# A change to a kernel

A Trainium2 kernel in raw Bass. Each change is traced through the code before it is run; then its result is given, and at the end why.

## The inputs

From the reference program:

~~~python
kernel_name = 'mk_conv_preact_d2_conv_nhwc768_r4_aff2fd'
~~~

The reference program's inputs, by name, type and shape:

~~~text
x: float32 [1, 16, 16, 192]
L0_conv_wq: float32 [192, 192]
L0_conv_bq: float32 [192]
L0_conv_wk: float32 [192, 192]
L0_conv_bk: float32 [192]
L0_conv_wv: float32 [192, 192]
L0_conv_bv: float32 [192]
L0_conv_wo: float32 [192, 192]
L0_conv_bo: float32 [192]
L0_conv_rel_pos_h: float32 [31, 16]
L0_conv_rel_pos_w: float32 [31, 16]
L1_conv_W_qkv: float32 [576, 192]
L1_conv_b_qkv: float32 [576]
L1_conv_A_q: float32 [4, 192]
L1_conv_B_q: float32 [192, 4]
L1_conv_A_v: float32 [4, 192]
L1_conv_B_v: float32 [192, 4]
L1_conv_rel_h: float32 [31, 16]
L1_conv_rel_w: float32 [31, 16]
L1_conv_W_proj: float32 [192, 192]
L1_conv_b_proj: float32 [192]
~~~

## The kernel

This version passes the check below.

~~~python
from contextlib import ExitStack
import concourse.bass as bass
from concourse import mybir
F32 = mybir.dt.float32
F32R = mybir.dt.float32r
ALU = mybir.AluOpType
ACT = mybir.ActivationFunctionType
AX = mybir.AxisListType
LAYERS = 2
P = 128
HW = 16
T = HW * HW
TT = T // P
C = 192
CH = 96
NC = C // CH
NH = 12
D = C // NH
G4 = 4
NG = NH // G4
PAIRS = NH // 2
GROUP = C // 32
R = 2 * HW - 1
RANK = 4
EPS = 1e-5
SCALE = [float(D) ** 0.5, float(D) ** -0.5]
LORA_SCALE = 1.0 / RANK
VW = 32
def attention_layers(nc, x, w_in0, w_out0, w_in1, w_out1, lora, rel, out):
    ctx = ExitStack()
    with ctx:
        def sb(name, shape, dt=F32):
            return ctx.enter_context(nc.sbuf_tensor(name, shape, dt))
        def sem(name):
            return ctx.enter_context(nc.semaphore(name))
        ident = sb("ident", [P, P])
        ident_r = sb("ident_r", [P, P], F32R)
        busy = sb("busy", [P, P], mybir.dt.bfloat16)
        group = sb("group", [CH, CH])
        member = sb("member", [CH, GROUP])
        warm = sb("warm", [1, 1])
        pow_exp = sb("pow_exp", [CH, NC])
        onehot = sb("onehot", [P, HW, HW])
        head_mask = sb("head_mask", [P, G4])
        pick_q = sb("pick_q", [P, G4, 64], F32R)
        pick_k = sb("pick_k", [P, G4, 64], F32R)
        pick_rh = sb("pick_rh", [P, G4, 64], F32R)
        pick_rl = sb("pick_rl", [P, G4, 64], F32R)
        win = [sb(f"win{l}", [CH + 1, NC, 3 * C]) for l in range(LAYERS)]
        wout = [sb(f"wout{l}", [P, 2, C]) for l in range(LAYERS)]
        lora_ab = sb("lora_ab", [RANK, 4, C])
        lora_rows = sb("lora_rows", [P, 4, C])
        rel_raw = sb("rel_raw", [P, LAYERS, 2 * R])
        rel_s = sb("rel_s", [P, LAYERS, 2, R])
        wide_hi = sb("wide_hi", [P, LAYERS, R], F32R)
        wide_lo = sb("wide_lo", [P, LAYERS, R], F32R)
        step = sb("step", [P, LAYERS, HW, HW])
        step_hi = sb("step_hi", [P, LAYERS, HW, HW], F32R)
        step_lo = sb("step_lo", [P, LAYERS, HW, HW], F32R)
        table_h = [sb(f"table_h{l}", [P, 2, HW, HW, G4], F32R) for l in range(LAYERS)]
        table_w = [sb(f"table_w{l}", [P, 2, R, G4], F32R) for l in range(LAYERS)]
        xt = [sb(f"xt{l}", [CH, NC, T]) for l in range(LAYERS)]
        stats = sb("stats", [CH, LAYERS, NC, 6])
        spread = sb("spread", [CH, NC, GROUP, 6])
        eps_records = sb("eps_records", [CH, NC, GROUP, 6])
        mv = sb("mv", [CH, LAYERS, NC, 2])
        rstd = sb("rstd", [CH, LAYERS, NC])
        xn = sb("xn", [CH + 1, NC, T])
        zq = sb("zq", [P, NG, T], F32R)
        zk = sb("zk", [P, NG, T], F32R)
        va = sb("va", [P, TT, NH, VW])
        rr_hi = sb("rr_hi", [P, NG, T], F32R)
        rr_lo = sb("rr_lo", [P, NG, T], F32R)
        qs = sb("qs", [P, NH, T], F32R)
        ks = sb("ks", [P, NH, T], F32R)
        nm = sb("nm", [P, PAIRS, 2, TT])
        nmhl = sb("nmhl", [P, PAIRS, 2, TT, 2], F32R)
        pt = sb("pt", [P, PAIRS, 2, TT, T])
        ot = sb("ot", [P, NG, T])
        rinv = sb("rinv", [P, NG, TT, G4])
        on = sb("on", [P, TT, C])
        ont = sb("ont", [P, 2, T])
        res = sb("res", [P, TT, C])
        ps = ctx.enter_context(nc.psum_tensor("ps", [P, 8, 512], F32))
        ld_x, ld_rel, ld_lora, stored = (sem(n) for n in ("ld_x", "ld_rel", "ld_lora", "stored"))
        ld_win = [sem(f"ld_win{l}") for l in range(LAYERS)]
        ld_wout = [sem(f"ld_wout{l}") for l in range(LAYERS)]
        zeroed, made_ident, made_group, made_ones, made_va, key_rows_sb = (sem(n) for n in (
            "zeroed", "made_ident", "made_group", "made_ones", "made_va", "key_rows_sb"))
        made_member, made_mask, made_pick = (sem(n) for n in ("made_member", "made_mask", "made_pick"))
        pick_zero, made_keys, made_ident_r, made_busy = (sem(n) for n in (
            "pick_zero", "made_keys", "made_ident_r", "made_busy"))
        (gn_ps, qk_ps, v_ps, rel_ps, k_ps, q_ps, r_ps, s_ps, st_ps, nmt_ps, o_ps, oq_ps, ont_ps,
         y_ps, lora_ps) = (sem(n) for n in (
            "gn_ps", "qk_ps", "v_ps", "rel_ps", "k_ps", "q_ps", "r_ps", "s_ps", "st_ps", "nmt_ps",
            "o_ps", "oq_ps", "ont_ps", "y_ps", "lora_ps"))
        (warmed, xt_sb, rels_sb, z_hi, rr_hi_sb, moved_act, nmt_sb, p_sb, ont_sb,
         ot_act, res_act) = (sem(n) for n in (
            "warmed", "xt_sb", "rels_sb", "z_hi", "rr_hi_sb", "moved_act", "nmt_sb", "p_sb",
            "ont_sb", "ot_act", "res_act"))
        (step_sb, parts_hi, parts_lo, wide_sb, pool_parts, tab_h, tab_w, bn, spread_sb, mv_sb, xn_sb, z_lo, v_sb, rr_lo_sb, moved_dve,
         max_sb, nm_hi, nm_lo, ot_sb, ri_sb, on_sb, wl_sb, res_dve) = (sem(n) for n in (
            "step_sb", "parts_hi", "parts_lo", "wide_sb", "pool_parts", "tab_h", "tab_w", "bn", "spread_sb", "mv_sb", "xn_sb", "z_lo", "v_sb",
            "rr_lo_sb", "moved_dve", "max_sb", "nm_hi", "nm_lo", "ot_sb", "ri_sb", "on_sb",
            "wl_sb", "res_dve"))
        rstd_sb = sem("rstd_sb")
        lora_zero, lora_sb = sem("lora_zero"), sem("lora_sb")
        X_BANK = [6, 7]
        GN_BANK = 4
        V_BANK = 3
        REL_BANK = 4
        K_BANK, Q_BANK, R_BANK = [1, 0, 0], [0, 1, 1], [2, 6, 2]
        S_BANK = [4, 5]
        ST_BANK = [6, 0]
        O_BANK, NM_BANK = [2, 2, 5], 3
        ONT_BANK = [3, 2]
        Y_BANK = 6
        LORA_BANK = [2, 3]
        ACT_MOVES = [("q", 0, 0), ("k", 0, 0), ("k", 1, 0), ("q", 1, 0), ("r", 0, 0), ("q", 1, 1),
                     ("r", 1, 0), ("r", 1, 1), ("k", 2, 0), ("k", 2, 1), ("q", 2, 0), ("r", 2, 0)]
        DVE_MOVES = [("q", 0, 1), ("k", 0, 1), ("k", 1, 1), ("r", 0, 1), ("q", 2, 1), ("r", 2, 1)]
        BUSY_AT_START = 33
        BUSY_BEFORE_RECORDS, BUSY_BEFORE_QK = [0, 8], [18, 2]
        ON_ROWS = [P, C - P]
        REL_ORDER = [(1, 0), (1, 1), (0, 0), (0, 1)]
        out_tokens = out.rearrange("b h w c -> (b h w) c").rearrange("(t p) c -> p t c", p=P)
        block = ctx.enter_context(nc.Block())
        @block.sync
        def _(sp):
            sp.dma_start(xt[0][:, :, :], x.rearrange("(k p) t -> p k t", p=CH)).then_inc(ld_x, 16)
            for l, (w_in, w_out) in enumerate(((w_in0, w_out0), (w_in1, w_out1))):
                for ic in range(NC):
                    sp.dma_start(win[l][0:CH, ic, :], w_in[ic * CH:(ic + 1) * CH, :]).then_inc(ld_win[l], 16)
                sp.dma_start(win[l][CH:CH + 1, 0, :], w_in[C:C + 1, :]).then_inc(ld_win[l], 16)
                if l == 0:
                    sp.dma_start(rel_raw[:, :, :], rel).then_inc(ld_rel, 16)
                    sp.dma_start(lora_ab[:, :, :], lora).then_inc(ld_lora, 16)
                sp.dma_start(wout[l][:, 0, :], w_out[0:P, :]).then_inc(ld_wout[l], 16)
                sp.dma_start(wout[l][0:C - P, 1, :], w_out[P:C, :]).then_inc(ld_wout[l], 16)
                sp.dma_start(wout[l][C - P:C - P + 1, 1, :], w_out[C:C + 1, :]).then_inc(ld_wout[l], 16)
            sp.wait_ge(res_act, 1)
            sp.wait_ge(res_dve, 1)
            sp.dma_start(out_tokens, res[:, :, :]).then_inc(stored, 16)
            sp.wait_ge(stored, 16)
        def by_heads(part, columns):
            return part.unsqueeze(2).to_broadcast([P, columns, G4])
        def head_columns(columns):
            return head_mask[:, :].unsqueeze(1).to_broadcast([P, columns, G4])
        def rel_src(which, half):
            v = ps[0:64, REL_BANK + 2 * which + half, 0:8 * NG * HW]
            if which == 0:
                return v.rearrange("p (h g w) -> p g h w", g=NG, w=HW)
            return v.rearrange("p (w g h) -> p g h w", g=NG, h=HW)
        def rel_dst(tile, which, half):
            v = tile[64 * which:64 * which + 64, :, :].rearrange("p g (h w) -> p g h w", w=HW)
            return v[:, :, 8 * half:8 * half + 8, :] if which == 0 else v[:, :, :, 8 * half:8 * half + 8]
        def chunk_rows(which, g):
            m = 64 * (g + NG * which)
            return ps[m % P:m % P + 64, m // P, 0:T]
        def move_args(l, move):
            kind, g, odd = move
            bank, tile, r, done = {"k": (K_BANK, ks, 0, k_ps), "q": (Q_BANK, qs, 0, q_ps),
                                   "r": (R_BANK, qs, 64, r_ps)}[kind]
            return (tile[r:r + 64, G4 * g + odd:G4 * g + odd + 3:2, :],
                    ps[64 * odd:64 * odd + 64, bank[g], :].rearrange("p (u t) -> p u t", t=T),
                    done, NG * l + g + 1)
        def key_onehots(n):
            return ks[64:P, 3 * n:3 * n + 3, :]
        onehots = onehot[64:P, :, :].rearrange("p a b -> p (a b)").unsqueeze(1).to_broadcast([64, 3, T])
        @block.gpsimd
        def _(pool):
            def inverse_deviation(l):
                pool.wait_ge(mv_sb, NC * l + NC)
                pool.tensor_tensor(rstd[:, l, :], mv[:, l, :, 1], pow_exp[:, :],
                                   ALU.pow).then_inc(rstd_sb, 1)
            pool.memset(ident[:, :], 0.0).then_inc(zeroed, 1)
            pool.wait_ge(zeroed, 1)
            pool.affine_select(out=ident[:, :], in_=ident[:, :], compare_op=ALU.not_equal, fill=1.0,
                               base=0, pattern=[[-1, P]], channel_multiplier=1).then_inc(made_ident, 1)
            pool.memset(group[:, :], 1.0).then_inc(zeroed, 1)
            pool.wait_ge(zeroed, 2)
            gv = group[:, :].rearrange("p (g k) -> p g k", k=GROUP)
            pool.affine_select(out=gv, in_=gv, compare_op=ALU.is_ge, fill=0.0, base=0,
                               pattern=[[-GROUP, CH // GROUP], [0, GROUP]],
                               channel_multiplier=1).then_inc(zeroed, 1)
            pool.wait_ge(zeroed, 3)
            pool.affine_select(out=gv, in_=gv, compare_op=ALU.is_ge, fill=0.0, base=GROUP - 1,
                               pattern=[[GROUP, CH // GROUP], [0, GROUP]],
                               channel_multiplier=-1).then_inc(made_group, 1)
            pool.memset(pow_exp[:, :], -0.5).then_inc(zeroed, 1)
            for n, (row, steps, first) in enumerate(((66, [-1, 0], 1), (81, [0, -1], 0),
                                                     (97, [-1, 0], 1), (112, [0, -1], 0))):
                pool.wait_ge(key_rows_sb, 2 + n)
                pool.affine_select(out=onehot[:, first:, :], in_=onehot[:, first:, :], compare_op=ALU.not_equal,
                                   fill=1.0, base=-row,
                                   pattern=[[steps[0], HW - first], [steps[1], HW]],
                                   channel_multiplier=1).then_inc(key_rows_sb, 1)
            inverse_deviation(0)
            pool.wait_ge(xn_sb, NC)
            def split_steps(l):
                pool.wait_ge(step_sb, 1)
                pool.tensor_copy(step_hi[:, l, :, :], step[:, l, :, :]).then_inc(pool_parts, 1)
                pool.tensor_copy(wide_hi[:, l, :], rel_s[:, l, 1, :]).then_inc(pool_parts, 1)
                pool.wait_ge(pool_parts, 2)
                pool.tensor_tensor(step_lo[:, l, :, :], step[:, l, :, :], step_hi[:, l, :, :].bitcast(F32),
                                   ALU.subtract).then_inc(pool_parts, 1)
                pool.tensor_tensor(wide_lo[:, l, :], rel_s[:, l, 1, :], wide_hi[:, l, :].bitcast(F32),
                                   ALU.subtract).then_inc(pool_parts, 1)
                pool.wait_ge(pool_parts, 4)
            def spread_steps(l, part):
                pool.tensor_tensor(table_h[l][:, part, :, :, :].rearrange("p i k j -> p (i k) j"),
                                   by_heads((step_hi, step_lo)[part][:, l, :, :].rearrange("p i k -> p (i k)").bitcast(F32),
                                            HW * HW),
                                   head_columns(HW * HW), ALU.mult).then_inc(tab_h, 1)
            def spread_wide(l, part):
                pool.tensor_tensor(table_w[l][:, part, :, :],
                                   by_heads((wide_hi, wide_lo)[part][:, l, :].bitcast(F32), R),
                                   head_columns(R), ALU.mult).then_inc(tab_w, 1)
            pool.wait_ge(made_mask, 1)
            pool.wait_ge(parts_hi, 1)
            spread_steps(0, 0)
            pool.wait_ge(parts_lo, 2)
            spread_steps(0, 1)
            pool.wait_ge(tab_h, 2)
            for n in range(2, 4):
                pool.tensor_copy(key_onehots(n), onehots).then_inc(made_keys, 1)
            pool.wait_ge(made_keys, 4)
            pool.memset(va[:, :, :, D:VW], 0.0).then_inc(zeroed, 1)
            pool.wait_ge(zeroed, 5)
            pool.memset(va[:, :, :, D:D + 1], 1.0).then_inc(made_va, 1)
            pool.wait_ge(made_va, 1)
            pool.memset(lora_rows[:, :, :], 0.0).then_inc(lora_zero, 1)
            pool.wait_ge(lora_zero, 1)
            pool.wait_ge(ld_lora, 16)
            pool.tensor_copy(lora_rows[0:RANK, :, :], lora_ab[:, :, :]).then_inc(lora_sb, 1)
            pool.wait_ge(lora_sb, 1)
            def split_maxima(l, p):
                pool.wait_ge(max_sb, NH * l + 2 * p + 2)
                pool.tensor_copy(nmhl[:, p, :, :, 0], nm[:, p, :, :]).then_inc(nm_hi, 1)
                pool.wait_ge(nm_hi, PAIRS * l + p + 1)
                pool.tensor_tensor(nmhl[:, p, :, :, 1], nm[:, p, :, :], nmhl[:, p, :, :, 0].bitcast(F32),
                                   ALU.subtract).then_inc(nm_lo, 1)
            for p in range(PAIRS):
                split_maxima(0, p)
            split_steps(1)
            for part in range(2):
                spread_wide(1, part)
                spread_steps(1, part)
            pool.wait_ge(tab_w, 4)
            pool.wait_ge(tab_h, 4)
            inverse_deviation(1)
            for p in range(PAIRS):
                split_maxima(1, p)
        @block.scalar
        def _(act):
            def copy(dst, src, scale=1.0):
                return act.activation(dst, src, ACT.Copy, scale=scale)
            def layer_input():
                for ic in range(NC):
                    act.wait_ge(bn, NC + ic + 1)
                    copy(xt[1][:, ic, :], ps[0:CH, X_BANK[ic], 0:T]).then_inc(xt_sb, 1)
            act.activation(warm[:, :], nc.const_aps.scalar_like(0.0, warm[:, :]), ACT.Exp).then_inc(warmed, 1)
            act.wait_ge(made_ident, 1)
            by_head = ident[:, :].rearrange("p (s j c) -> p j s c", s=2, j=G4)
            by_pos = ident[:, :].rearrange("p (k j) -> p j k", j=G4)
            copy(ident_r[:, :], ident[:, :]).then_inc(made_ident_r, 1)
            for n in range(2):
                copy(pick_k[:, :, :].rearrange("p j (s r c) -> p r j s c", s=2, r=2)[:, n],
                     by_head).then_inc(made_pick, 1)
            for n in range(2):
                copy(pick_q[:, :, :].rearrange("p j (r s c) -> p r j s c", s=2, r=2)[:, n],
                     by_head).then_inc(made_pick, 1)
            copy(pick_rh[:, :, 2:33], by_pos[:, :, 1:32]).then_inc(made_pick, 1)
            copy(pick_rl[:, :, 33:64], by_pos[:, :, 1:32]).then_inc(made_pick, 1)
            act.wait_ge(ld_rel, 16)
            for l in range(LAYERS):
                copy(rel_s[:, l, :, :].rearrange("p s r -> p (s r)"), rel_raw[:, l, :],
                     scale=1.0 / SCALE[l]).then_inc(rels_sb, 1)
            act.wait_ge(key_rows_sb, 6)
            copy(key_onehots(0), onehots).then_inc(made_keys, 1)
            act.wait_ge(step_sb, 1)
            copy(step_hi[:, 0, :, :], step[:, 0, :, :]).then_inc(parts_hi, 1)
            act.wait_ge(rels_sb, LAYERS)
            copy(wide_hi[:, 0, :], rel_s[:, 0, 1, :]).then_inc(parts_hi, 1)
            copy(key_onehots(1), onehots).then_inc(made_keys, 1)
            def move(l, n):
                dst, src, done, count = move_args(l, ACT_MOVES[n])
                act.wait_ge(done, count)
                copy(dst, src).then_inc(moved_act, 1)
            def max_rows(l, p):
                act.wait_ge(nmt_ps, PAIRS * l + p + 1)
                copy(qs[64:66, 2 * p:2 * p + 2, :], ps[0:2, NM_BANK, :].rearrange("p (a t) -> p a t", t=T)
                     ).then_inc(nmt_sb, 1)
            def probabilities(l, p):
                act.wait_ge(st_ps, PAIRS * l + p + 1)
                act.activation(pt[:, p, :, :, :].rearrange("p a k t -> p a (k t)"),
                               ps[:, ST_BANK[p % 2]:ST_BANK[p % 2] + 2, :], ACT.Exp,
                               scale=SCALE[l]).then_inc(p_sb, 1)
            for l in range(LAYERS):
                if l == 1:
                    layer_input()
                for which in range(2):
                    for g in range(NG):
                        act.wait_ge(qk_ps, 3 * l + (64 * (g + NG * which)) // P + 1)
                        copy((zq, zk)[which][0:64, g, :], chunk_rows(which, g)).then_inc(z_hi, 1)
                move(l, 0)
                for n, (which, half) in enumerate(REL_ORDER):
                    act.wait_ge(rel_ps, 4 * l + n + 1)
                    copy(rel_dst(rr_hi, which, half), rel_src(which, half)).then_inc(rr_hi_sb, 1)
                    if n == 0:
                        move(l, 1)
                for n in range(2, 10):
                    move(l, n)
                max_rows(l, 0)
                move(l, 10)
                max_rows(l, 1)
                probabilities(l, 0)
                move(l, 11)
                for p in range(1, PAIRS):
                    if p + 1 < PAIRS:
                        max_rows(l, p + 1)
                    probabilities(l, p)
                act.wait_ge(o_ps, NG * l + 3)
                copy(ot[:, 2, :], ps[:, O_BANK[2], 0:T]).then_inc(ot_act, 1)
                for kc in range(2):
                    act.wait_ge(ont_ps, 2 * l + kc + 1)
                    copy(ont[0:ON_ROWS[kc], kc, :],
                         ps[0:ON_ROWS[kc], ONT_BANK[kc], 0:T]).then_inc(ont_sb, 1)
            act.wait_ge(y_ps, NC + 1)
            copy(res[:, 0, :], ps[:, Y_BANK, 0:C]).then_inc(res_act, 1)
        @block.vector
        def _(dve):
            dve.memset(busy[:, :], 0.0).then_inc(made_busy, 1)
            dve.memset(xn[CH:CH + 1, 0, :], 1.0).then_inc(made_ones, 1)
            dve.memset(ont[C - P:C - P + 1, 1, :], 1.0).then_inc(made_ones, 1)
            dve.memset(onehot[:, :, :], 0.0).then_inc(key_rows_sb, 1)
            dve.memset(pick_rh[:, :, 0:2].bitcast(F32), 0.0).then_inc(pick_zero, 1)
            dve.memset(pick_rh[:, :, 33:64].bitcast(F32), 0.0).then_inc(pick_zero, 1)
            dve.memset(pick_rl[:, :, 0:33].bitcast(F32), 0.0).then_inc(pick_zero, 1)
            dve.wait_ge(key_rows_sb, 1)
            dve.memset(onehot[64:66, :, :], 1.0).then_inc(key_rows_sb, 1)
            dve.wait_ge(made_ident, 1)
            dve.tensor_reduce(head_mask[:, :], ident[:, :].rearrange("p (s j c) -> p j s c", s=2, j=G4),
                              AX.XY, ALU.add).then_inc(made_mask, 1)
            dve.tensor_reduce(member[:, :], ident[0:CH, 0:CH].rearrange("p (g k) -> p k g", k=GROUP),
                              AX.X, ALU.add).then_inc(made_member, 1)
            dve.memset(eps_records[:, :, :, :], 0.0).then_inc(made_member, 1)
            dve.wait_ge(made_member, 2)
            dve.tensor_scalar(eps_records[:, :, :, 2:6:3],
                              member[:, :].unsqueeze(1).unsqueeze(3).to_broadcast([CH, NC, GROUP, 2]),
                              EPS * T / 2, None, ALU.mult).then_inc(made_member, 1)
            def move(l, n):
                dst, src, done, count = move_args(l, DVE_MOVES[n])
                dve.wait_ge(done, count)
                dve.tensor_copy(dst, src).then_inc(moved_dve, 1)
            def normalise(l, g):
                dve.wait_ge(oq_ps, NG * l + g + 1)
                q = ps[:, O_BANK[g], T:2 * T].rearrange("p (t j d) -> p t j d", t=TT, j=G4)
                dve.reciprocal(rinv[:, g, :, :], q[:, :, :, D]).then_inc(ri_sb, 1)
                dve.wait_ge(ri_sb, NG * l + g + 1)
                dve.tensor_tensor(
                    on[:, :, 64 * g:64 * g + 64].rearrange("p t (j d) -> p t j d", d=D), q[:, :, :, 0:D],
                    rinv[:, g, :, :].unsqueeze(3).to_broadcast([P, TT, G4, D]), ALU.mult).then_inc(on_sb, 1)
            def maxima(l, p):
                for a in range(2):
                    dve.wait_ge(s_ps, NH * l + 2 * p + a + 1)
                    dve.tensor_reduce(nm[:, p, a, :], ps[:, S_BANK[a], :].rearrange("p (t k) -> p t k", k=T),
                                      AX.X, ALU.max, negate=True).then_inc(max_sb, 1)
            def out_columns(l, g):
                dve.wait_ge(o_ps, NG * l + g + 1)
                dve.tensor_copy(ot[:, g, :], ps[:, O_BANK[g], 0:T]).then_inc(ot_sb, 1)
            def values(l):
                dve.wait_ge(v_ps, l + 1)
                dve.tensor_copy(va[:, :, :, 0:D], ps[:, V_BANK, 0:TT * C].rearrange("p (t h d) -> p t h d", t=TT, d=D)
                                ).then_inc(v_sb, 1)
            def lora(s):
                dve.wait_ge(ld_win[1], 48)
                dve.wait_ge(lora_ps, s + 1)
                cols = win[1][0:CH, :, 2 * s * C:(2 * s + 1) * C]
                dve.scalar_tensor_tensor(
                    out=cols, in0=ps[0:CH, LORA_BANK[s], 0:2 * C].rearrange("p (k n) -> p k n", k=NC),
                    scalar=LORA_SCALE, in1=cols, op0=ALU.mult, op1=ALU.add).then_inc(wl_sb, 1)
            for l in range(LAYERS):
                for ic in range(NC):
                    if l == 0:
                        dve.wait_ge(ld_x, 16)
                        source = xt[0][:, ic, :]
                    else:
                        dve.wait_ge(y_ps, ic + 1)
                        source = ps[0:CH, X_BANK[ic], 0:T]
                    dve.bn_stats(stats[:, l, ic, :], source).then_inc(bn, 1)
                dve.wait_ge(bn, NC * l + NC)
                dve.tensor_tensor(spread[:, :, :, :],
                                  stats[:, l, :, :].unsqueeze(2).to_broadcast([CH, NC, GROUP, 6]),
                                  member[:, :].unsqueeze(1).unsqueeze(3).to_broadcast([CH, NC, GROUP, 6]),
                                  ALU.mult).then_inc(spread_sb, 1)
                dve.wait_ge(gn_ps, l + 1)
                for ic in range(NC):
                    dve.bn_aggr(mv[:, l, ic, :], ps[0:CH, GN_BANK, 6 * GROUP * ic:6 * GROUP * (ic + 1)]
                                ).then_inc(mv_sb, 1)
                if l == 0:
                    dve.wait_ge(rels_sb, LAYERS)
                    heights = rel_s[:, :, 0, :]
                    ahead = bass.AP(heights.tensor, heights.offset, [*heights.ap[0:2], [1, HW], [1, HW]])
                    dve.tensor_tensor(step[:, :, :, :], ahead,
                                      rel_s[:, :, 0, 0:HW].unsqueeze(3).to_broadcast([P, LAYERS, HW, HW]),
                                      ALU.subtract).then_inc(step_sb, 1)
                dve.wait_ge(mv_sb, NC * l + NC)
                if l == 1:
                    lora(0)
                    dve.wait_ge(xt_sb, NC)
                dve.wait_ge(rstd_sb, l + 1)
                for ic in range(NC):
                    dve.tensor_scalar(xn[0:CH, ic, :], xt[l][:, ic, :], mv[:, l, ic, 0:1],
                                      rstd[:, l, ic:ic + 1], ALU.subtract, ALU.mult).then_inc(xn_sb, 1)
                if l == 1:
                    lora(1)
                if l == 0:
                    dve.wait_ge(parts_hi, 2)
                    dve.tensor_tensor(wide_lo[:, 0, :], rel_s[:, 0, 1, :], wide_hi[:, 0, :].bitcast(F32),
                                      ALU.subtract).then_inc(parts_lo, 1)
                    dve.wait_ge(step_sb, 1)
                    dve.tensor_tensor(step_lo[:, 0, :, :], step[:, 0, :, :], step_hi[:, 0, :, :].bitcast(F32),
                                      ALU.subtract).then_inc(parts_lo, 1)
                    dve.wait_ge(made_mask, 1)
                    dve.wait_ge(parts_lo, 1)
                    for part, half in enumerate((wide_hi, wide_lo)):
                        dve.tensor_tensor(table_w[0][:, part, :, :], by_heads(half[:, 0, :].bitcast(F32), R),
                                          head_columns(R), ALU.mult).then_inc(tab_w, 1)
                for which in range(2):
                    for g in range(NG):
                        z = (zq, zk)[which]
                        dve.wait_ge(z_hi, 6 * l + NG * which + g + 1)
                        dve.tensor_tensor(z[64:P, g, :], chunk_rows(which, g), z[0:64, g, :].bitcast(F32),
                                          ALU.subtract).then_inc(z_lo, 1)
                move(l, 0)
                for n, (which, half) in enumerate(REL_ORDER):
                    dve.wait_ge(rr_hi_sb, 4 * l + n + 1)
                    dve.tensor_tensor(rel_dst(rr_lo, which, half), rel_src(which, half),
                                      rel_dst(rr_hi, which, half).bitcast(F32),
                                      ALU.subtract).then_inc(rr_lo_sb, 1)
                    if n == 0:
                        move(l, 1)
                move(l, 2)
                move(l, 3)
                values(l)
                maxima(l, 0)
                maxima(l, 1)
                move(l, 4)
                maxima(l, 2)
                maxima(l, 3)
                move(l, 5)
                for p in range(4, PAIRS):
                    maxima(l, p)
                out_columns(l, 0)
                normalise(l, 0)
                out_columns(l, 1)
                normalise(l, 1)
                normalise(l, 2)
            dve.wait_ge(y_ps, NC + 2)
            dve.tensor_copy(res[:, 1, :], ps[:, Y_BANK + 1, 0:C]).then_inc(res_dve, 1)
        @block.tensor
        def _(pe):
            mm = pe.matmul
            def keep_busy(n, bank=5):
                for _ in range(n):
                    mm(ps[:, bank, 0:P], busy[:, :], busy[:, :], start=True, stop=True)
            pe.wait_ge(made_busy, 1)
            keep_busy(BUSY_AT_START)
            def group_records(l):
                records = ps[0:CH, GN_BANK, 0:NC * GROUP * 6]
                pe.wait_ge(made_group, 1)
                pe.wait_ge(made_member, 3)
                mm(records, group[:, :], eps_records[:, :, :, :].rearrange("p i k s -> p (i k s)"),
                   start=True, stop=False)
                pe.wait_ge(spread_sb, l + 1)
                mm(records, group[:, :], spread[:, :, :, :].rearrange("p i k s -> p (i k s)"),
                   start=False, stop=True).then_inc(gn_ps, 1)
            def moved(l, *moves):
                for engine_moves, signal in ((ACT_MOVES, moved_act), (DVE_MOVES, moved_dve)):
                    last = max((engine_moves.index(m) + 1 for m in moves if m in engine_moves), default=0)
                    if last:
                        pe.wait_ge(signal, len(engine_moves) * l + last)
            def both(kind, g):
                return (kind, g, 0), (kind, g, 1)
            def key_rows(l, g):
                if g == 0:
                    pe.wait_ge(made_pick, 2)
                    pe.wait_ge(z_lo, 6 * l + NG + 1)
                elif g == 1:
                    pe.wait_ge(z_lo, 6 * l + NG + 2)
                    moved(l, *both("q", 0))
                else:
                    pe.wait_ge(z_lo, 6 * l + NG + 3)
                    moved(l, *both("k", 1))
                for u in range(2):
                    last = mm(ps[:, K_BANK[g], u * T:(u + 1) * T],
                              pick_k[:, 2 * u:2 * u + 2, :].rearrange("p j n -> p (j n)"), zk[:, g, :],
                              start=True, stop=True)
                last.then_inc(k_ps, 1)
            def query_rows(l, g):
                if g == 0:
                    pe.wait_ge(made_pick, 6)
                    pe.wait_ge(z_lo, 6 * l + 2)
                elif g == 1:
                    moved(l, *both("k", 0))
                else:
                    moved(l, *both("q", 1))
                for u in range(2):
                    last = mm(ps[:, Q_BANK[g], u * T:(u + 1) * T],
                              pick_q[:, 2 * u:2 * u + 2, :].rearrange("p j n -> p (j n)"), zq[:, g, :],
                              start=True, stop=True)
                last.then_inc(q_ps, 1)
            def relative_rows(l, g):
                if g == 0:
                    pe.wait_ge(pick_zero, 3)
                    pe.wait_ge(z_lo, 6 * l + 6)
                elif g == 1:
                    pe.wait_ge(rr_lo_sb, 4 * l + 2)
                else:
                    moved(l, *both("r", 0))
                for part, (pick, rr, split) in enumerate(((pick_rh, rr_hi, rr_hi_sb), (pick_rl, rr_lo, rr_lo_sb))):
                    pe.wait_ge(split, 4 * l + 4)
                    for u in range(2):
                        last = mm(ps[:, R_BANK[g], u * T:(u + 1) * T],
                                  pick[:, 2 * u:2 * u + 2, :].rearrange("p j n -> p (j n)"), rr[:, g, :],
                                  start=(part == 0 and u == 0), stop=(part == 1), skip_group_check=True)
                last.then_inc(r_ps, 1)
            def scores(l, p, heads=(0, 1)):
                if p == 0:
                    pe.wait_ge(made_keys, 4)
                    pe.wait_ge(rr_lo_sb, 4 * l + 4)
                moved(l, *both("k", p // 2), *both("q", p // 2), *both("r", p // 2))
                for a in heads:
                    if p >= 1:
                        pe.wait_ge(max_sb, NH * l + 2 * p + a - 1)
                    for t in range(TT):
                        last = mm(ps[:, S_BANK[a], t * T:(t + 1) * T],
                                  qs[:, 2 * p + a, t * P:(t + 1) * P], ks[:, 2 * p + a, :],
                                  start=True, stop=True)
                    last.then_inc(s_ps, 1)
            def turn_max(l, p):
                if p == 0:
                    pe.wait_ge(made_ident_r, 1)
                    pe.wait_ge(v_sb, l + 1)
                else:
                    pe.wait_ge(nmt_sb, PAIRS * l + p)
                pe.wait_ge(nm_lo, PAIRS * l + p + 1)
                for a in range(2):
                    for t in range(TT):
                        last = mm(ps[0:2, NM_BANK, a * T + t * P:a * T + (t + 1) * P], nmhl[:, p, a, t, :],
                                  ident_r[:, :], start=True, stop=True)
                last.then_inc(nmt_ps, 1)
            def scores_t(l, p):
                if p == 0:
                    moved(l, *both("r", 1))
                elif p == 1:
                    moved(l, *both("k", 2), *both("q", 2))
                else:
                    pe.wait_ge(p_sb, PAIRS * l + p - 1)
                pe.wait_ge(nmt_sb, PAIRS * l + p + 1)
                for a in range(2):
                    for t in range(TT):
                        last = mm(ps[:, ST_BANK[p % 2] + a, t * T:(t + 1) * T],
                                  ks[:, 2 * p + a, t * P:(t + 1) * P], qs[:, 2 * p + a, :],
                                  start=True, stop=True)
                last.then_inc(st_ps, 1)
            def probs_v(l, g):
                if g == 0:
                    moved(l, *both("r", 2))
                    pe.wait_ge(v_sb, l + 1)
                    pe.wait_ge(made_va, 1)
                elif g == 1:
                    pe.wait_ge(on_sb, NG * l + 1)
                else:
                    pe.wait_ge(max_sb, NH * l + NH)
                pe.wait_ge(p_sb, PAIRS * l + 2 * g + 2)
                for t in range(TT):
                    for j in range(G4):
                        last = mm(ps[32 * j:32 * j + 32, O_BANK[g], 0:T], va[:, t, G4 * g + j, :],
                                  pt[:, 2 * g + j // 2, j % 2, t, :], start=(t == 0), stop=(t == TT - 1))
                last.then_inc(o_ps, 1)
            def turn_out(l, g):
                if g < 2:
                    pe.wait_ge(ot_sb, 2 * l + g + 1)
                else:
                    pe.wait_ge(ot_act, l + 1)
                for t in range(TT):
                    last = pe.transpose(ps[:, O_BANK[g], T + t * P:T + (t + 1) * P],
                                        ot[:, g, t * P:(t + 1) * P], ident[:, :])
                last.then_inc(oq_ps, 1)
            def turn_on(l, kc):
                pe.wait_ge(on_sb, NG * l + 2 + kc)
                for t in range(TT):
                    last = pe.transpose(ps[0:ON_ROWS[kc], ONT_BANK[kc], t * P:(t + 1) * P],
                                        on[:, t, kc * P:kc * P + ON_ROWS[kc]], ident[:, :])
                last.then_inc(ont_ps, 1)
            def residual(l, m):
                pe.wait_ge(p_sb, PAIRS * l + PAIRS - 1)
                if l == 0:
                    mm(ps[0:CH, Y_BANK + m, 0:T], ident[0:CH, 0:CH], xt[0][:, m, :], start=True,
                       stop=False, skip_group_check=True)
                else:
                    pe.wait_ge(xt_sb, NC)
                    for ic in range(NC):
                        mm(ps[:, Y_BANK + m, ic * CH:(ic + 1) * CH], xt[1][:, ic, m * P:(m + 1) * P],
                           ident[0:CH, 0:CH], start=(ic == 0), stop=False, is_transpose=True,
                           skip_group_check=True)
            def output_product(l, kc, m):
                k = ON_ROWS[kc] + kc
                if l == 0:
                    return mm(ps[0:CH, Y_BANK + m, 0:T], wout[0][0:k, kc, m * CH:(m + 1) * CH],
                              ont[0:k, kc, :], start=False, stop=(kc == 1), skip_group_check=True)
                return mm(ps[:, Y_BANK + m, 0:C], ont[0:k, kc, m * P:(m + 1) * P],
                          wout[1][0:k, kc, :], start=False, stop=(kc == 1), skip_group_check=True)
            def lora_columns(s):
                pe.wait_ge(lora_sb, 1)
                for ic in range(NC):
                    last = mm(ps[0:CH, LORA_BANK[s], ic * C:(ic + 1) * C],
                              lora_rows[:, s, ic * CH:(ic + 1) * CH], lora_rows[:, 2 + s, :],
                              start=True, stop=True)
                last.then_inc(lora_ps, 1)
            def values(l, t):
                for ic in range(NC):
                    rows = CH + 1 - ic
                    last = mm(ps[:, V_BANK, t * C:(t + 1) * C], xn[0:rows, ic, t * P:(t + 1) * P],
                              win[l][0:rows, ic, 2 * C:3 * C], start=(ic == 0 and t == 0), stop=(ic == 1), skip_group_check=True)
                if t == 1:
                    last.then_inc(v_ps, 1)
            for l in range(LAYERS):
                keep_busy(BUSY_BEFORE_RECORDS[l])
                group_records(l)
                if l == 1:
                    lora_columns(0)
                    lora_columns(1)
                keep_busy(BUSY_BEFORE_QK[l])
                pe.wait_ge(xn_sb, 2 * l + 1)
                pe.wait_ge(made_ones, 2)
                pe.wait_ge(ld_win[l], 48)
                if l == 1:
                    pe.wait_ge(wl_sb, 1)
                for ic, m in ((0, 0), (1, 0), (0, 1), (1, 1), (0, 2), (1, 2)):
                    if (ic, m) == (1, 0):
                        pe.wait_ge(xn_sb, 2 * l + 2)
                    rows = CH + 1 - ic
                    last = mm(ps[:, m, 0:T], win[l][0:rows, ic, m * P:(m + 1) * P], xn[0:rows, ic, :],
                              start=(ic == 0), stop=(ic == 1))
                    if ic == 1:
                        last.then_inc(qk_ps, 1)
                if l == 1:
                    pe.wait_ge(wl_sb, 2)
                values(l, 0)
                query_rows(l, 0)
                pe.wait_ge(z_lo, 6 * l + NG)
                pe.wait_ge(tab_w, 2 * l + 2)
                for which, half in REL_ORDER:
                    if (which, half) == (0, 0):
                        pe.wait_ge(tab_h, 2 * l + 2)
                    for i in range(8 * half, 8 * half + 8):
                        if which == 0:
                            moving = zq[:, :, i * HW:(i + 1) * HW]
                        else:
                            moving = zq[:, :, :].rearrange("p g (h w) -> p g h w", w=HW)[:, :, :, i]
                        b, c = REL_BANK + 2 * which + half, (i % 8) * NG * HW
                        for part in range(2):
                            if which == 0:
                                rows = table_h[l][:, part, HW - 1 - i, :, :]
                            else:
                                rows = table_w[l][:, part, HW - 1 - i:2 * HW - 1 - i, :]
                            last = mm(ps[0:64, b, c:c + NG * HW], rows.rearrange("p r j -> p (r j)"), moving,
                                      start=(part == 0), stop=(part == 1))
                    last.then_inc(rel_ps, 1)
                    if (which, half) == (1, 0):
                        key_rows(l, 0)
                key_rows(l, 1)
                query_rows(l, 1)
                values(l, 1)
                relative_rows(l, 0)
                relative_rows(l, 1)
                scores(l, 0)
                key_rows(l, 2)
                relative_rows(l, 2)
                scores(l, 1)
                query_rows(l, 2)
                turn_max(l, 0)
                scores(l, 2)
                scores_t(l, 0)
                turn_max(l, 1)
                scores_t(l, 1)
                scores(l, 3)
                turn_max(l, 2)
                scores_t(l, 2)
                turn_max(l, 3)
                scores(l, 4)
                scores_t(l, 3)
                probs_v(l, 0)
                scores(l, 5)
                turn_max(l, 4)
                scores_t(l, 4)
                turn_out(l, 0)
                turn_max(l, 5)
                scores_t(l, 5)
                probs_v(l, 1)
                turn_out(l, 1)
                probs_v(l, 2)
                residual(l, 0)
                turn_out(l, 2)
                turn_on(l, 0)
                residual(l, 1)
                turn_on(l, 1)
                pe.wait_ge(ld_wout[l], 48)
                pe.wait_ge(ont_sb, 2 * l + 1)
                for m in range(2):
                    output_product(l, 0, m)
                pe.wait_ge(ont_sb, 2 * l + 2)
                for m in range(2):
                    output_product(l, 1, m).then_inc(y_ps, 1)
def kernel(**inputs):
    import numpy as _np
    import concourse.bacc as _bacc
    from concourse import mybir as _mybir
    from concourse.bass_utils import run_bass_kernel_spmd as _run
    nc = _bacc.Bacc("TRN2", target_bir_lowering=False, num_devices=1)
    w = {name: _np.asarray(a) for name, a in inputs.items()}
    def with_bias(row, weights, bias):
        return _np.insert(weights, row, bias, axis=0)
    def columns(rel):
        return _np.tile(rel[::-1].T, (P // D, 1))
    packed = {
        "x": w["x"].reshape(T, C).T,
        "w_in0": with_bias(C, _np.concatenate([w[f"L0_conv_w{n}"] for n in "qkv"], axis=1),
                           _np.concatenate([w[f"L0_conv_b{n}"] for n in "qkv"])),
        "w_out0": with_bias(C, w["L0_conv_wo"], w["L0_conv_bo"]),
        "w_in1": with_bias(C, w["L1_conv_W_qkv"].T, w["L1_conv_b_qkv"]),
        "w_out1": with_bias(C, w["L1_conv_W_proj"].T, w["L1_conv_b_proj"]),
        "lora": _np.stack([w["L1_conv_A_q"], w["L1_conv_A_v"], w["L1_conv_B_q"].T, w["L1_conv_B_v"].T], axis=1),
        "rel": _np.concatenate([columns(w[n]) for n in ("L0_conv_rel_pos_h", "L0_conv_rel_pos_w",
                                                        "L1_conv_rel_h", "L1_conv_rel_w")], axis=1)
        .reshape(P, LAYERS, 2 * R),
    }
    arrays, args = {}, []
    for name, a in packed.items():
        a = _np.ascontiguousarray(a)
        arrays[f"in_{name}_dram"] = a
        args.append(nc.dram_tensor(f"in_{name}_dram", a.shape, _mybir.dt.from_np(a.dtype), kind="ExternalInput").ap())
    args.append(nc.dram_tensor("out_0_dram", (1, HW, HW, C), F32, kind="ExternalOutput").ap())
    attention_layers(nc, *args)
    r = _run(nc, [arrays], core_ids=[0])
    return r.results[0]["out_0_dram"]
~~~

## The check

Each version is built for the chip and then run in the instruction-level simulator with its race detector on. The run must end, and the outputs must be finite and agree with the reference within bounds. A version can fail by a data race, a semaphore race, a deadlock, NaN or inf, wrong values, a read of memory that it has not written, or a refusal by the build. The simulator fills memory that was never written with NaN and refuses most reads of bytes that still belong to an earlier tile.

## Change 1, to the kernel above

~~~diff
--- before.py
+++ after.py
@@ -106,7 +106,7 @@
         rstd_sb = sem("rstd_sb")
         lora_zero, lora_sb = sem("lora_zero"), sem("lora_sb")
         X_BANK = [6, 7]
-        GN_BANK = 4
+        GN_BANK = [4, 0]
         V_BANK = 3
         REL_BANK = 4
         K_BANK, Q_BANK, R_BANK = [1, 0, 0], [0, 1, 1], [2, 6, 2]
@@ -120,14 +120,15 @@
                      ("r", 1, 0), ("r", 1, 1), ("k", 2, 0), ("k", 2, 1), ("q", 2, 0), ("r", 2, 0)]
         DVE_MOVES = [("q", 0, 1), ("k", 0, 1), ("k", 1, 1), ("r", 0, 1), ("q", 2, 1), ("r", 2, 1)]
         BUSY_AT_START = 33
-        BUSY_BEFORE_RECORDS, BUSY_BEFORE_QK = [0, 8], [18, 2]
+        BUSY_BEFORE_RECORDS, BUSY_BEFORE_QK = [0, 0], [14, 2]
         ON_ROWS = [P, C - P]
         REL_ORDER = [(1, 0), (1, 1), (0, 0), (0, 1)]
         out_tokens = out.rearrange("b h w c -> (b h w) c").rearrange("(t p) c -> p t c", p=P)
         block = ctx.enter_context(nc.Block())
         @block.sync
         def _(sp):
-            sp.dma_start(xt[0][:, :, :], x.rearrange("(k p) t -> p k t", p=CH)).then_inc(ld_x, 16)
+            for ic in range(NC):
+                sp.dma_start(xt[0][:, ic, :], x[ic * CH:(ic + 1) * CH, :]).then_inc(ld_x, 16)
             for l, (w_in, w_out) in enumerate(((w_in0, w_out0), (w_in1, w_out1))):
                 for ic in range(NC):
                     sp.dma_start(win[l][0:CH, ic, :], w_in[ic * CH:(ic + 1) * CH, :]).then_inc(ld_win[l], 16)
@@ -170,9 +171,10 @@
         @block.gpsimd
         def _(pool):
             def inverse_deviation(l):
-                pool.wait_ge(mv_sb, NC * l + NC)
-                pool.tensor_tensor(rstd[:, l, :], mv[:, l, :, 1], pow_exp[:, :],
-                                   ALU.pow).then_inc(rstd_sb, 1)
+                for ic in range(NC):
+                    pool.wait_ge(mv_sb, NC * l + ic + 1)
+                    pool.tensor_tensor(rstd[:, l, ic:ic + 1], mv[:, l, ic, 1:2], pow_exp[:, ic:ic + 1],
+                                       ALU.pow).then_inc(rstd_sb, 1)
             pool.memset(ident[:, :], 0.0).then_inc(zeroed, 1)
             pool.wait_ge(zeroed, 1)
             pool.affine_select(out=ident[:, :], in_=ident[:, :], compare_op=ALU.not_equal, fill=1.0,
@@ -383,21 +385,22 @@
             for l in range(LAYERS):
                 for ic in range(NC):
                     if l == 0:
-                        dve.wait_ge(ld_x, 16)
+                        dve.wait_ge(ld_x, 16 * (ic + 1))
                         source = xt[0][:, ic, :]
                     else:
                         dve.wait_ge(y_ps, ic + 1)
                         source = ps[0:CH, X_BANK[ic], 0:T]
                     dve.bn_stats(stats[:, l, ic, :], source).then_inc(bn, 1)
-                dve.wait_ge(bn, NC * l + NC)
-                dve.tensor_tensor(spread[:, :, :, :],
-                                  stats[:, l, :, :].unsqueeze(2).to_broadcast([CH, NC, GROUP, 6]),
-                                  member[:, :].unsqueeze(1).unsqueeze(3).to_broadcast([CH, NC, GROUP, 6]),
-                                  ALU.mult).then_inc(spread_sb, 1)
-                dve.wait_ge(gn_ps, l + 1)
-                for ic in range(NC):
-                    dve.bn_aggr(mv[:, l, ic, :], ps[0:CH, GN_BANK, 6 * GROUP * ic:6 * GROUP * (ic + 1)]
-                                ).then_inc(mv_sb, 1)
+                    if l == 0 and ic == 0:
+                        dve.wait_ge(made_member, 1)
+                    dve.wait_ge(bn, NC * l + ic + 1)
+                    dve.tensor_tensor(spread[:, ic, :, :],
+                                      stats[:, l, ic, :].unsqueeze(1).to_broadcast([CH, GROUP, 6]),
+                                      member[:, :].unsqueeze(2).to_broadcast([CH, GROUP, 6]),
+                                      ALU.mult).then_inc(spread_sb, 1)
+                for ic in range(NC):
+                    dve.wait_ge(gn_ps, NC * l + ic + 1)
+                    dve.bn_aggr(mv[:, l, ic, :], ps[0:CH, GN_BANK[ic], 0:6 * GROUP]).then_inc(mv_sb, 1)
                 if l == 0:
                     dve.wait_ge(rels_sb, LAYERS)
                     heights = rel_s[:, :, 0, :]
@@ -409,8 +412,8 @@
                 if l == 1:
                     lora(0)
                     dve.wait_ge(xt_sb, NC)
-                dve.wait_ge(rstd_sb, l + 1)
-                for ic in range(NC):
+                for ic in range(NC):
+                    dve.wait_ge(rstd_sb, NC * l + ic + 1)
                     dve.tensor_scalar(xn[0:CH, ic, :], xt[l][:, ic, :], mv[:, l, ic, 0:1],
                                       rstd[:, l, ic:ic + 1], ALU.subtract, ALU.mult).then_inc(xn_sb, 1)
                 if l == 1:
@@ -468,14 +471,15 @@
             pe.wait_ge(made_busy, 1)
             keep_busy(BUSY_AT_START)
             def group_records(l):
-                records = ps[0:CH, GN_BANK, 0:NC * GROUP * 6]
                 pe.wait_ge(made_group, 1)
                 pe.wait_ge(made_member, 3)
-                mm(records, group[:, :], eps_records[:, :, :, :].rearrange("p i k s -> p (i k s)"),
-                   start=True, stop=False)
-                pe.wait_ge(spread_sb, l + 1)
-                mm(records, group[:, :], spread[:, :, :, :].rearrange("p i k s -> p (i k s)"),
-                   start=False, stop=True).then_inc(gn_ps, 1)
+                for ic in range(NC):
+                    records = ps[0:CH, GN_BANK[ic], 0:GROUP * 6]
+                    mm(records, group[:, :], eps_records[:, ic, :, :].rearrange("p k s -> p (k s)"),
+                       start=True, stop=False)
+                    pe.wait_ge(spread_sb, NC * l + ic + 1)
+                    mm(records, group[:, :], spread[:, ic, :, :].rearrange("p k s -> p (k s)"),
+                       start=False, stop=True).then_inc(gn_ps, 1)
             def moved(l, *moves):
                 for engine_moves, signal in ((ACT_MOVES, moved_act), (DVE_MOVES, moved_dve)):
                     last = max((engine_moves.index(m) + 1 for m in moves if m in engine_moves), default=0)
@@ -629,9 +633,10 @@
                     last.then_inc(v_ps, 1)
             for l in range(LAYERS):
                 keep_busy(BUSY_BEFORE_RECORDS[l])
+                if l == 1:
+                    lora_columns(0)
                 group_records(l)
                 if l == 1:
-                    lora_columns(0)
                     lora_columns(1)
                 keep_busy(BUSY_BEFORE_QK[l])
                 pe.wait_ge(xn_sb, 2 * l + 1)
~~~

### Trace

1. The hunks in order:
- `GN_BANK` becomes `[4, 0]`: chunk 1's records move to PSUM bank 0.
- `BUSY_BEFORE_RECORDS, BUSY_BEFORE_QK` become `[0, 0], [14, 2]`: fewer dummy products into bank 5.
- The x load becomes two DMAs, `xt[0][:, 0, :]` and `xt[0][:, 1, :]`, each adding 16 to `ld_x`.
- `inverse_deviation` does one [96, 1] power per chunk; `rstd_sb` now counts 2 per layer.
- DVE start: `ld_x` waits of 16 then 32, `spread` per chunk, a `made_member` wait, `spread_sb` 2 per layer, `gn_ps` 2 per layer, and `bn_aggr` from two banks at columns 0:36.
- DVE `xn`: `rstd_sb` wait per chunk.
- `group_records`: two accumulation groups, one per bank.
- `lora_columns(0)` (bank 2) moves ahead of `group_records(1)`.

2. Banks. Does bank 0 still have a reader when layer 1 writes its records there? Its last layer 0 use is `scores_t(0, 5)`, with `ST_BANK[1] + 0` = 0 and bank 1, read by `probabilities(0, 5)`. `probs_v(0, 2)` made PE wait for `p_sb` >= 6, so ACT is finished. Bank 4 was last `S_BANK[0]`; `pe.wait_ge(max_sb, NH * l + NH)` covers it. In layer 0 nothing used bank 0 before.
Next writer of bank 0: the qk product m = 0, behind `xn_sb` >= 2l+1. DVE issues the first `xn` only after `wait_ge(mv_sb, NC * l + NC)`, so both `bn_aggr` reads of banks 4 and 0 are complete by then. While DVE reads bank 4 for chunk 0, PE may write bank 0, which is a different bank. The 14 dummy products go to bank 5, which DVE does not read there. No collision.

3. Accumulation. For each chunk, the eps product has `start=True` and the spread product has `start=False` over the same 36 columns of 96 partitions. The groups lie in different banks, so clearing one leaves the other's written-bits alone. `bn_aggr` takes 6*GROUP = 36 values, the same six records as the old slices 0:36 and 36:72. Values agree.

4. `spread` and `stats`. DVE chunk 0: `bn_stats` makes `bn` 1, the wait for `bn` >= 1 precedes the read, and `spread_sb` becomes 1. Chunk 1: `bn` 2, `spread_sb` 2. Layer 1 gives 3 and 4. PE waits `NC * l + ic + 1`, i.e. 1, 2, 3, 4. The chunk 1 write touches `spread[:, 1]`, disjoint from what PE reads for chunk 0. Layer 1's overwrite of `spread[:, 0]` comes after `gn_ps` >= 2 in layer 0, so the old reads are over. `member` was written earlier, and DVE had already waited `made_member` >= 2. The broadcasts are [96, 6, 6] on both inputs, matching `spread[:, ic, :, :]`. This part is sound.

5. `mv` and `rstd`. Pool waits `mv_sb` 1 and 2 in layer 0, 3 and 4 in layer 1, and reads `mv[:, l, ic, 1:2]`. DVE waits `rstd_sb` 1, 2, then 3, 4. Each producer is one engine, and `bn_aggr` of chunk 1 writes other bytes than pool reads for chunk 0. All three operands are [96, 1] in SBUF, legal for GpSimd. No wait with an old count survives: `gn_ps`, `spread_sb` and `rstd_sb` appear only at the changed places.

6. `lora_columns(0)` before the records. It writes bank 2, whose last reader is ACT's `ont` copy for kc = 1 (`ONT_BANK[1]` = 2); PE waited `ont_sb` >= 2 before the last output products. `lora_sb` was raised by pool in layer 0, before its maxima work, so this wait cannot block the records. `lora_ps` still counts 1 then 2. DVE `lora(0)` may read bank 2 while PE writes bank 3: different banks. qk m = 2 writes bank 2 only after `wl_sb` >= 1. Closed by that wait.

7. Progress. DVE emits both spreads before its first `gn_ps` wait, and PE needs spread 1, then spread 2. ACT's `layer_input` needs `bn` 3 and 4, both raised without waiting on ACT's layer 1 work. No cycle.

8. The split x load. SP issues two DMAs back to back with no wait between them:
`sp.dma_start(xt[0][:, ic, :], x[ic * CH:(ic + 1) * CH, :]).then_inc(ld_x, 16)`.
DVE then does `dve.wait_ge(ld_x, 16 * (ic + 1))`, which is >= 16 for chunk 0, and reads `xt[0][:, 0, :]`. Does 16 mean that the first DMA has landed? Each destination has 96 partitions, so k = 16 engines take part, and each posts its own +1. The Trainium skill page "DMA: Bandwidth & Descriptors" states that completion is not FIFO per issuing engine, and that when two DMAs in flight share a semaphore, the count for the earlier one can be filled by the later one's engine completions. For example, 12 increments from the chunk 0 DMA and 4 from the chunk 1 DMA make 16, with four engines' share of chunk 0 missing. The same SP queue does not order them.

9. Could another line close that? Before the first `bn_stats`, DVE waits on `made_ident`, `key_rows_sb` and `made_member`, none of which comes from a DMA. Nothing makes SP wait between the two starts. The second wait, 32, is the full total and safe, but `bn_stats` for chunk 0 precedes it. So the wait for 16 can be met by different increments.
The old load was a single DMA with a wait for its whole 16. The other DMA semaphores in the kernel shared by several loads (`ld_win`, `ld_wout`) are only waited at 48, their full total. `ld_x` at 16 is the only partial-total wait on a shared DMA semaphore.

10. What shows first. The unordered increments are present on every schedule, since both DMAs are issued before any wait on `ld_x`. They are a fault of the semaphore itself; the possibly unlanded `xt[0][:, 0, :]` read is its consequence. Banks, counts, shapes and the moved LoRA product hold. The remaining uncertainty is whether the detector treats two DMAs of one issuing queue as ordered. The forecast is a semaphore race on `ld_x`.

Verdict before the run: it fails with a semaphore race (chance of passing: 20 in 100).

### Result

The version failed with a semaphore race.

~~~text
SemaphoreRace: DVE (I-382) waits for semaphore $100 ld_x >= 16, which can be met by SP (I-52) (incremented it to 16) and also by SP (I-53) (incremented it to 32): on hardware the wait may pass after either.
~~~

## Trying a fix

Step 8 found it: I-382 is the chunk 0 `bn_stats` side's wait for `ld_x` >= 16; I-52 and I-53 are SP's two x loads, totals 16 and 32. Each chunk needs its own semaphore. `ld_win` and `ld_wout` wait for full totals.

~~~diff
--- before.py
+++ after.py
@@ -83,5 +83,6 @@
         res = sb("res", [P, TT, C])
         ps = ctx.enter_context(nc.psum_tensor("ps", [P, 8, 512], F32))
-        ld_x, ld_rel, ld_lora, stored = (sem(n) for n in ("ld_x", "ld_rel", "ld_lora", "stored"))
+        ld_rel, ld_lora, stored = (sem(n) for n in ("ld_rel", "ld_lora", "stored"))
+        ld_x = [sem(f"ld_x{ic}") for ic in range(NC)]
         ld_win = [sem(f"ld_win{l}") for l in range(LAYERS)]
         ld_wout = [sem(f"ld_wout{l}") for l in range(LAYERS)]
@@ -129,5 +130,5 @@
         def _(sp):
             for ic in range(NC):
-                sp.dma_start(xt[0][:, ic, :], x[ic * CH:(ic + 1) * CH, :]).then_inc(ld_x, 16)
+                sp.dma_start(xt[0][:, ic, :], x[ic * CH:(ic + 1) * CH, :]).then_inc(ld_x[ic], 16)
             for l, (w_in, w_out) in enumerate(((w_in0, w_out0), (w_in1, w_out1))):
                 for ic in range(NC):
@@ -386,5 +387,5 @@
                 for ic in range(NC):
                     if l == 0:
-                        dve.wait_ge(ld_x, 16 * (ic + 1))
+                        dve.wait_ge(ld_x[ic], 16)
                         source = xt[0][:, ic, :]
                     else:
~~~

Each wait for 16 now counts one DMA only, so no increment of the other load can meet it, and both loads stay in flight together. DVE has waited for both before it writes `xn`, and PE's `residual` follows through later semaphores. One more semaphore stays below the 256 on the core, of which some are reserved. The risk left is a fault in the per-chunk records or the moved LoRA product that the first message hid; the recount of banks and counts finds none. Chance of passing: 93 in 100.

The patched version passed the check.

The pass confirms that one semaphore per chunk removes the race. A second semaphore is not the only cure: with one shared `ld_x`, a wait for the full 32 before chunk 0 would also be safe, but it would hold chunk 0 until both loads had landed. It cures the fault: each wait for 16 now counts one DMA only, and no order is added. Both loads may still be in flight together, and the per-chunk records and the moved `lora_columns(0)` stay, so only one more semaphore is spent. Those other hunks passed together, none tested alone, and the patched version was not run on a chip.

## Why change 1 failed

A wait for a count of DMA increments is safe from an increment that it did not count only if that increment is ordered after the wait or after the increments that were counted. The second load's increments are ordered after neither: SP starts that load without waiting for DVE or for the first load, and completion is not FIFO per issuing engine. Before the change one DMA was the only source of `ld_x`. A chip is exposed too: the skill page for DMA records stale reads from this pattern on trn2.

The trace in hindsight. The forecast was right. Step 8 decided it, by quoting the two unwaited starts and the wait for 16. Step 9 showed that no other DVE wait covers the load and that `ld_win` and `ld_wout` are waited only at their total of 48.

Step 10 says that "both DMAs are issued before any wait on `ld_x`". SP has no wait between the starts, but nothing orders DVE's wait after the second one. The race needs only that they are unordered.

The result settles step 10's doubt: the detector does not treat the completions of these two DMAs as ordered, although SP issues both. The patched version keeps the split records, the bank 0 group and the moved `lora_columns(0)`, and its pass supports steps 2 to 7 in the simulator.

To carry over. When one DMA is split into several on the same semaphore, check every wait below their full total. It is safe only if the increments that it does not count are ordered after the wait or after the increments that it counts. Otherwise wait for the full total, or give the DMAs that are waited for apart a semaphore of their own, even when one queue issues them all.
